# A change to a kernel

A Trainium2 kernel in raw Bass. Each change is traced through the code before it is run; then its result is given, and at the end why.

## The inputs

The reference program's inputs, by name, type and shape:

~~~text
x: float32 [2, 256, 512]
ctx_1024: float32 [2, 512, 128]
mask_SxS2_ff0: float32 [256, 512]
L0_attn_q_weight: float32 [512, 512]
L0_attn_q_scale: float32 [512]
L0_attn_k_weight: float32 [128, 512]
L0_attn_k_scale: float32 [128]
L0_attn_v_weight: float32 [128, 512]
L0_attn_v_scale: float32 [128]
L0_attn_o_weight: float32 [512, 512]
L0_attn_o_scale: float32 [512]
L0_ffn_qweight: int32 [8, 512, 16]
L0_ffn_lut4: float32 [512, 16]
L0_ffn_lut8: float32 [512, 256]
L0_ffn_bias: float32 [512]
~~~

## The kernel

This version passes the check below. Parts that the changes do not touch are left out, as marked.

~~~python
from contextlib import ExitStack
import concourse.bass as bass
from concourse import mybir
F32 = mybir.dt.float32
BF16 = mybir.dt.bfloat16
I32 = mybir.dt.int32
U8 = mybir.dt.uint8
ALU = mybir.AluOpType
ACT = mybir.ActivationFunctionType
AX = mybir.AxisListType
P = 128
B, S, D = 2, 256, 512
T2 = 512
H, G, HD = 32, 8, 16
R = H // G
N = B * S
NT = N // P
DT = D // P
QT = S // P
KV = G * HD
VW = 32
Q_PART = (0, 0, 1, 1, 0, 2)
# ... lines 23 to 28 stand in the diff
SAFE = 1e30
LUT = 16
PLANES = 4
EARLY = 2
LEAVES = 6
BITS = 32
# ... lines 35 to 44 stand in the diff
MORE_STEPS = ((G + 1, (0, 0, 6, 0, 6, 0, 0, 0, 4, 0)),
              (2 * G + 1, (0, 0, 0, 9, 0, 0, 0, 0)),
              (3 * G + 1, (0, 0, 0, 0, 0, 0, 0, 0)))
LAG = {"norm_x2": 0, "project_o": 1, "ffn": 1, "turn_x1": 1, "turn_o": 0, "turn_x2": 0, "turn_w": 0}
Q_STEPS = 5
AHEAD = 3
WARM = (28, 28)
def layer(u):
    return u // (B * G)
def batch(u):
    return u // G % B
def group(u):
    return u % G
def key_tiles(u):
    return (T2 if layer(u) else S) // P
def first_chunk(u):
    return sum(key_tiles(v) for v in range(u))
def fills(u):
    return R * QT if layer(u) else R
def row_block(u, i):
# ... lines 65 to 70 stand in the diff
        held = []
        for n in range(LUT // 2):
            place, after = (-1, 0) if n == 0 else free_at.pop(0)
# ... lines 74 to 76 left out
            while len(held) > 1 and held[-1][0] == held[-2][0]:
                level, source = held.pop()
# ... lines 79 to 85 left out
    steps, _ = table_plan()
    pace, left = {}, Q_STEPS + len(steps)
# ... lines 88 to 97 left out
        due = sum(k == "leaf" for k in kinds[:max(done + AHEAD, 0)])
# ... lines 99 to 101 left out
def kernel_body(nc, x_tok, x_T, wq_T, wkv_T, wo_T, scales_in, v_scale, o_scale,
# ... lines 103 to 125 left out
    with ExitStack() as stack:
        def sb(name, shape, dt=F32):
            return stack.enter_context(nc.sbuf_tensor(name, shape, dt))
        def sem(name):
            return stack.enter_context(nc.semaphore(name))
        ident = sb("ident", [P, P])
        ones = sb("ones", [P, P])
        xT = sb("xT", [P, DT, N])
        wqT = sb("wqT", [P, DT, D])
        wkvT = sb("wkvT", [P, DT, 2 * KV])
# ... lines 136 to 142 stand in the diff
        V2 = sb("V2", [P, B * T2 // P, G, VW])
# ... lines 144 to 150 stand in the diff
        lut = sb("lut", [P, DT, LUT])
        vo_scales = maskq[:].rearrange("p q t -> p (q t)")[:, 0:KV + D]
        planes = sb("planes", [P, DT, PLANES, WORDS], I32)
        scl = sb("scl", [P, DT + 1])
        wsum = sb("wsum", [P, DT + 1])
# ... lines 156 to 162 stand in the diff
        limit = sb("limit", [P, 4])
        guard_tmp = sb("guard_tmp", [P, 2, P])
        stats = sb("stats", [P, QT, 6])
        mv = sb("mv", [P, QT, 2])
        var = sb("var", [P, QT])
        root = sb("root", [P, 3, QT])
        def free(slot, start, size):
            return SM[:, slot].rearrange("p a t -> p (a t)")[:, start:start + size]
# ... lines 171 to 173 left out
        abs_kv = free(0, DT * (D + 2 * KV) + D, 2 * KV)
        wo_raw = free(1, 0, DT * D).rearrange("p (i o) -> p i o", i=DT)
        cT = free(1, DT * D, B * T2)
        cN = free(1, DT * D + B * T2, B * T2)
        qf = (free(2, 0, DT * S).rearrange("p (o n) -> p o n", o=DT), SM[:, 2, DT:2 * DT, S:T2])
# ... lines 179 to 197 stand in the diff
        PT = stack.enter_context(nc.psum_tensor("PT", [P, T_RING, 512], F32))
        PA = stack.enter_context(nc.psum_tensor("PA", [P, 2, 512], F32))
        PO = stack.enter_context(nc.psum_tensor("PO", [P, 512], F32))
        PM = stack.enter_context(nc.psum_tensor("PM", [P, 512], F32))
        PS = stack.enter_context(nc.psum_tensor("PS", [P, 512], F32))
        def q_psum(b, o):
            bank = 2 * b + o // 2
            return (PS[:] if bank == 3 else PT[:, bank, :])[:, (o % 2) * S:(o % 2 + 1) * S]
# ... lines 206 to 215 stand in the diff
        ld_wkv = sem("ld_wkv")
        ld_scales = sem("ld_scales")
        ld_wo = sem("ld_wo")
        ld_xn = sem("ld_xn")
        ld_ctx = sem("ld_ctx")
        ld_mask = sem("ld_mask")
        ld_lut = sem("ld_lut")
        const_ready = sem("const_ready")
# ... lines 224 to 229 left out
        signs = sem("signs")
        abs_ready = sem("abs_ready")
        sums_ready = sem("sums_ready")
        scales = sem("scales")
        wo_scaled = sem("wo_scaled")
        q_ready = sem("q_ready")
        q_out = sem("q_out")
        v_out = sem("v_out")
# ... lines 238 to 246 stand in the diff
        a_full = sem("a_full")
        sm_ready = sem("sm_ready")
        sub_done = sem("sub_done")
        t_full = sem("t_full")
        exp_done = sem("exp_done")
        pv_done = sem("pv_done")
        po_free = sem("po_free")
        pm_full = sem("pm_full")
        pm_free = sem("pm_free")
# ... lines 256 to 264 stand in the diff
        y_sent = sem("y_sent")
        block = stack.enter_context(nc.Block())
        def dma_tile(eng, dst, src, s):
            eng.dma_start(dst, src).then_inc(s, 16)
        @block.sync
        def _(sp):
            dma_tile(sp, wkv_raw, wkv_T.rearrange("(t p) n -> p t n", p=P), ld_wkv)
            dma_tile(sp, xT[:], x_T.rearrange("(t p) n -> p t n", p=P), ld_x)
            dma_tile(sp, wq_raw, wq_T.rearrange("(t p) n -> p t n", p=P), ld_wq)
            dma_tile(sp, cT, ctx_T, ld_ctx)
            dma_tile(sp, cN.rearrange("p (t d) -> p t d", d=KV), ctx.rearrange("(t p) d -> p t d", p=P), ld_ctx)
# ... lines 276 to 331 stand in the diff
            sp.wait_ge(y_sent, 16 * NT)
        @block.gpsimd
        def _(pool):
            own = [0]
            def link(ins):
                own[0] += 1
                ins.then_inc(pool_own, 1)
                pool.wait_ge(pool_own, own[0])
            nc.gpsimd.memset(ones[:], 1.0)
            link(nc.gpsimd.memset(ident[:], 0.0))
            nc.gpsimd.affine_select(out=ident[:], in_=ident[:], compare_op=ALU.not_equal, fill=1.0, base=0,
# ... lines 343 to 371 stand in the diff
            def link(ins):
                own[0] += 1
                ins.then_inc(act_own, 1)
                act.wait_ge(act_own, own[0])
# ... lines 376 to 380 left out
            nc.scalar.activation(wkvT[:], wkv_raw, ACT.Sign).then_inc(signs, 1)
            act.wait_ge(ld_wq, 16)
            nc.scalar.activation(wqT[:], wq_raw, ACT.Sign).then_inc(signs, 1)
            act.wait_ge(scales, 1)
            act.wait_ge(q_ready, 1)
            nc.scalar.activation(kf, PA[:, 0, :], ACT.Copy, scale=wsum[:, 4:5]).then_inc(q_out, 1)
            act.wait_ge(scales, 2)
            for b in range(B):
                for o in range(DT):
                    act.wait_ge(q_ready, 2 + b * (DT + 1) + (o | 1))
                    nc.scalar.activation(qf[b][:, o], q_psum(b, o), ACT.Copy,
                                         scale=wsum[:, o:o + 1]).then_inc(q_out, 1)
            act.wait_ge(ld_wo, 16)
            nc.scalar.activation(woT[:], wo_raw, ACT.Sign).then_inc(signs, 1)
            def exps(u, k):
# ... lines 396 to 407 stand in the diff
                    act.wait_ge(pm_full, u)
                nc.scalar.activation(OT, PO[:, 0:S], ACT.Copy).then_inc(po_free, 1)
            def side(what, t):
# ... lines 411 to 414 left out
                if what in ("turn_o", "turn_x2"):
                    nc.scalar.activation(oT2[t % 2], turned, ACT.Copy).then_inc(ps_free, 1)
                if what == "turn_x1":
                    if t >= 2:
                        act.wait_ge(x1_split, t - 1)
                    nc.scalar.activation(xq[:, t % 2], turned, ACT.Copy, scale=HD ** -0.5).then_inc(ps_free, 1)
                if what == "turn_w":
                    nc.scalar.activation(w_lowT[:, :, t * P:(t + 1) * P], turned, ACT.Copy).then_inc(ps_free, 1)
            def fill(o, n, where, merges_before):
                if where < 0 and o == 0:
                    act.wait_ge(ld_lut, 32)
                    act.wait_ge(q_ready, 2 + B * DT)
                if merges_before:
                    act.wait_ge(merged, merges_before)
# ... lines 429 to 437 stand in the diff
                        side(what, t)
                    for _ in range(FILL_PACE[first_chunk(u) + k]):
# ... lines 440 to 444 left out
        def _(dve):
            own = [0]
            def link(ins):
                own[0] += 1
                ins.then_inc(dve_own, 1)
                dve.wait_ge(dve_own, own[0])
            def step(ins):
                own[0] += 1
                ins.then_inc(dve_own, 1)
                value = own[0]
                yield
                dve.wait_ge(dve_own, value)
# ... lines 457 to 469 left out
            def scale(total, given, extra, out_):
                link(vec.tensor_scalar(out_, total, 1.0 / D, 1e-8, ALU.mult, ALU.max))
                return vec.scalar_tensor_tensor(out=out_, in0=out_, scalar=extra, in1=given, op0=ALU.mult, op1=ALU.mult)
# ... lines 473 to 483 left out
                def step(ins):
                    guards[0] += 1
                    ins.then_inc(guarded, 1)
                    dve.wait_ge(guarded, guards[0])
# ... lines 488 to 524 left out
            dve.wait_ge(const_ready, 1)
            dve.wait_ge(q_out, 1)
# ... lines 527 to 529 left out
                finish(split_q(n))
            link(scale(PM[:, P:P + KV], vo_scales[:, 0:KV], 1.0, sv))
# ... lines 532 to 544 stand in the diff
                vec.tensor_scalar(fits[:, 1:2], most, SAFE, None, ALU.is_lt).then_inc(scales, 2)
                dve.wait_ge(scales, 4)
                dve.reg_load(o_fits, fits[0:1, 1:2])
            def weights():
# ... lines 549 to 556 left out
                for kind, o, n, into, *source in STEPS_LOW:
# ... lines 558 to 562 left out
                    else:
                        vec.copy_predicated(inputs(place(into, o)), bit[:, o, n], inputs(place(source[0], o))).then_inc(merged, 1)
                        merges[0] += 1
                        yield
                        dve.wait_ge(merged, merges[0])
            merges = [0]
# ... lines 569 to 591 stand in the diff
                next(ready)
                tick()
                next(ready, None)
                t = batch(u) * QT
                for q in range(QT):
                    ins = vec.tensor_tensor(
# ... lines 598 to 600 left out
            def layernorm(src, dst, ready, t):
                n = len(src)
                for i in range(n):
                    ins = vec.bn_stats(stats[:, i], src[i])
                    if i == n - 1:
                        yield from step(ins)
                for i in range(n):
                    ins = vec.bn_aggr(mv[:, i], stats[:, i])
                yield from step(ins)
                v, y, guess, t1 = var[:, 0:n], root[:, 0, 0:n], root[:, 1, 0:n], root[:, 2, 0:n]
                yield from step(vec.tensor_scalar(v, mv[:, 0:n, 1], EPS, None, ALU.add))
                yield from step(vec.tensor_scalar(guess.bitcast(I32), v.bitcast(I32), 1, None, ALU.logical_shift_right))
                yield from step(vec.tensor_scalar(y.bitcast(I32), guess.bitcast(I32), -1.0, float(0x5F3759DF), ALU.mult, ALU.add))
                for _ in range(3):
                    yield from step(vec.scalar_tensor_tensor(out=t1, in0=y, scalar=-0.5, in1=y, op0=ALU.mult, op1=ALU.mult))
# ... lines 616 to 622 stand in the diff
                if what == "project_o":
                    if t == 0:
                        dve.wait_ge(ld_xn, 16)
                    dve.wait_ge(ps_full, PS_USE[(what, t)] + 1)
                    guard(o_fits, HUGE, *columns(PS[:].rearrange("p (a n) -> p a n", a=1)))
# ... lines 628 to 643 stand in the diff
                        yield from step(vec.tensor_tensor(tmp[:], O[:, t], x[:, t], ALU.add))
                        yield from layernorm([tmp[:]], [x[:, t]], x2_ready, t)
                    elif t == NT - QT:
                        sums_ = [tmp[:], xq[:, 0].rearrange("p o n -> p (o n)")]
                        for i in range(QT):
                            ins = vec.tensor_tensor(sums_[i], O[:, t + i], x[:, t + i], ALU.add)
                        yield from step(ins)
                        yield from layernorm(sums_, [x[:, t + i] for i in range(QT)], x2_ready, t)
                if what == "ffn":
# ... lines 653 to 655 left out
                    vec.tensor_tensor(tmp[:], tmp[:], ps_bank(what, t), ALU.add).then_inc(ps_free, 1)
# ... lines 657 to 659 left out
            def between():
# ... lines 661 to 665 left out
            def tick():
                next(rest, None)
# ... lines 668 to 690 stand in the diff
                    for n in range(max(STEPS[layer(u)], PACE[first_chunk(u) + k])):
                        if n < PACE[first_chunk(u) + k]:
# ... lines 693 to 702 left out
        def _(pe):
            mm = nc.tensor.matmul
            def sums(cols, total, n, ready):
                pe.wait_ge(abs_ready, ready)
                if n == 1:
                    last = mm(cols, total, ones[:, 0:1], start=True, stop=True)
                else:
                    last = mm(cols, ones[:], total, start=True, stop=True)
                return last
# ... lines 712 to 718 left out
            last.then_inc(q_ready, 1)
            sums(PM[:, DT:DT + 1], abs_kv[:, 0:KV], 1, 1)
            sums(PM[:, P:P + KV], abs_kv[:, KV:2 * KV], KV, 1).then_inc(sums_ready, 1)
            def project_q(b, tiles):
                for o in tiles:
                    for i in range(DT):
                        last = mm(q_psum(b, o), wqT[:, i, o * P:(o + 1) * P], xT[:, i, b * S:(b + 1) * S],
                                  start=(i == 0), stop=(i == DT - 1))
                    last.then_inc(q_ready, 1)
            pe.wait_ge(signs, 2)
            project_q(0, range(1))
            pe.wait_ge(scales, 1)
            for o in range(DT):
                last = sums(PM[:, o:o + 1], abs_q[:, o * P:(o + 1) * P], 1, 2)
            mm(PM[:, B_COL:B_COL + 4], ones[:], bound[:, 0:4], start=True, stop=True).then_inc(sums_ready, 1)
# ... lines 734 to 744 stand in the diff
                if i == 0:
                    if layer(u):
                        pe.wait_ge(ka2_ready, 16 * SLOTS)
                    else:
# ... lines 749 to 795 stand in the diff
                for r in range(R):
                    last = mm(PO[VW * r:VW * (r + 1), 0:S], V[:, batch(u) * key_tiles(u) + k, group(u), :],
                              PTs[:, c % PT_RING, r * S:(r + 1) * S], start=(k == 0), stop=(k == key_tiles(u) - 1),
                              tile_position=(0, VW * r))
                last.then_inc(pv_done, 1)
            def warm(bank, times):
                for _ in range(times):
                    mm(bank[:, 0:P], ones[:], ident[:], start=True, stop=True)
            def ps_claim(what, t, n):
# ... lines 805 to 817 stand in the diff
                    last = nc.tensor.transpose(PM[:, q * P:(q + 1) * P], OT[:, q * P:(q + 1) * P], ident[:])
                last.then_inc(pm_full, 1)
            def side(what, t):
# ... lines 821 to 824 left out
                if what == "turn_o":
                    pe.wait_ge(pm_free, (t // QT + 1) * G)
                if what == "turn_x1":
                    pe.wait_ge(x1_ready, t + 1)
# ... lines 829 to 834 left out
                if what == "project_o":
                    pe.wait_ge(wo_scaled, DT)
                    pe.wait_ge(ps_free, PS_USE[("turn_o", t)] + 1)
                    for i in range(DT):
                        last = mm(PS[:], tile[:, i, :], woT[:, i, :], start=(i == 0), stop=(i == DT - 1))
                elif what == "ffn":
                    turned = ("turn_x2", t if t < NT - QT else NT - 1)
                    pe.wait_ge(ps_free, max(PS_USE[turned], PS_USE[("turn_w", DT - 1)]) + 1)
# ... lines 843 to 849 stand in the diff
            for i in range(fills(0)):
# ... lines 851 to 868 stand in the diff
                        side(what, t)
            product(UNITS - 1, key_tiles(UNITS - 1) - 1)
            turn_unit(UNITS - 1)
            pe.wait_ge(exp_done, 2 * first_chunk(UNITS))
# ... lines 873 to 876 left out
def kernel(**inputs):
    import numpy as np
    import concourse.bacc as bacc
    from concourse.bass_utils import run_bass_kernel_spmd
# ... lines 881 to 893 stand in the diff
    nc = bacc.Bacc("TRN2", target_bir_lowering=False, num_devices=1)
    arrays, args = {}, []
# ... lines 896 to 903 left out
~~~

## The check

Each version is built for the chip and then run in the instruction-level simulator with its race detector on. The run must end, and the outputs must be finite and agree with the reference within bounds. A version can fail by a data race, a semaphore race, a deadlock, NaN or inf, wrong values, a read of memory that it has not written, or a refusal by the build. The simulator fills memory that was never written with NaN and refuses most reads of bytes that still belong to an earlier tile. The race detector takes semaphore waits and drains, with what follows from them, as order. Queue order serves between TensorE's matmuls and transposes, except in the row-tile case below; on another engine it does not order a compute instruction's write after an earlier compute instruction's read, whatever the distance. It also counts as data races, when nothing orders them, two engines on one PSUM bank and 32-partition quadrant, reads included; two matmuls from different row tiles of one tiling mode into one bank and quadrant; and two Pool instructions in which different Q7 cores both read or both write the same 16 partitions, the cores being counted from each operand's start partition. A wait on an engine's compute instruction covers its earlier compute instructions. Most reads of SBUF or PSUM bytes last written under another tensor's name are refused, padding included.

## Change 1, to the kernel above

~~~diff
--- before.py
+++ after.py
@@ -23,6 +23,10 @@
 K_PART = (0, 1, 0, 1, 2, 0)
 SLOTS = len(Q_PART)
 KR = SLOTS * HD
+MX_PARTS = 3
+KRM = KR + MX_PARTS
+MX_ROWS = MX_PARTS * R
+HT = P // HD
 EPS = 1e-5
 LOWEST = -3.4e38
 HUGE = 1e6
@@ -35,10 +39,14 @@
 WORDS = D // BITS
 UNITS = 2 * B * G
 SM_RING = 3
+MX_RING = 4
+L1 = B * G
+X1_KEPT = {L1 + 9: 2, L1 + 10: 3}
+ROWS_AHEAD = 2
+SCORES_AHEAD = 3
 PT_RING = 3
 T_RING = 3
 Q_SENDS = ((0, 0, 1), (0, 1, 2), (0, 2, 4), (1, 0, 4))
-Q_WRITES = (16, 32, 64, 80)
 Q_FIRST = 3
 SPREAD = (((0, 2), (4, 6)), ((0, 3), (7, 10)))
 STEPS = (4, 3)
@@ -65,6 +73,14 @@
     return i % R * QT + i // R
 def first_fill(u):
     return sum(fills(v) for v in range(u))
+def head_rows(g):
+    return slice(g * R % HT, g * R % HT + R)
+def upcoming(u):
+    if u + SCORES_AHEAD < L1:
+        return [(u + SCORES_AHEAD, i) for i in range(fills(u + SCORES_AHEAD))]
+    if L1 <= u + 2 < UNITS:
+        return [(u + 2, i) for i in range(fills(u + 2))]
+    return []
 def table_plan():
     steps, fills_, free_at, merges = [], [], [(i, 0) for i in range(LEAVES)], 0
     for o in range(DT):
@@ -136,7 +152,7 @@
         woT = sb("woT", [P, DT, D])
         x = sb("x", [P, NT, D])
         O = sb("O", [P, NT, D])
-        QA = sb("QA", [P, H, N], BF16)
+        QA = sb("QA", [P, B, HT, DT, S], BF16)
         KA1 = sb("KA1", [P, G, N], BF16)
         KA2 = sb("KA2", [P, G, B * T2], BF16)
         V1 = sb("V1", [P, NT, G, VW])
@@ -144,7 +160,8 @@
         SM = sb("SM", [P, SM_RING, R * QT, T2])
         PTs = sb("PTs", [P, PT_RING, R * S])
         maskq = sb("maskq", [P, QT, T2])
-        mx = sb("mx", [P, SM_RING, R * QT])
+        mx = sb("mx", [P, MX_RING, R * QT])
+        mx_left = sb("mx_left", [P, R * QT])
         rsum = sb("rsum", [P, QT, R, 1])
         masks = sb("masks", [P, DT, PLANES, WORDS, 8], I32)
         leaf = sb("leaf", [P, LEAVES - DT, D])
@@ -156,7 +173,7 @@
         biasb = sb("biasb", [P, D])
         oT = sb("oT", [P, DT, P])
         xq = sb("xq", [P, 2, DT, P])
-        parts = sb("parts", [P, 3, DT, P], BF16)
+        parts = sb("parts", [P, 3, DT, S], BF16)
         tmp = sb("tmp", [P, D])
         bound = sb("bound", [P, 4])
         fits = sb("fits", [P, 2], I32)
@@ -179,19 +196,23 @@
         kf = free(2, 2 * T2, N)
         abs_o = SM[:, 0, 0:D // S, S:T2]
         sv = free(2, 3 * T2, KV)
+        identb = free(2, 3 * T2 + KV, P // 2).bitcast(BF16)
+        mxb = free(2, 3 * T2 + KV + P // 2, QT * P).bitcast(BF16).rearrange("p (a q n) -> p a q n", a=2, q=QT)
+        mx_rows = SM[0:MX_ROWS, 2, DT, 0:S].bitcast(BF16).rearrange("p (a n) -> p a n", a=2)
         so = tmp[:]
         B_COL = 8
-        pt_flat = PTs[:].rearrange("p a t -> p (a t)").bitcast(BF16)
         q_parts = [flat[:, 0:3 * DT * S].rearrange("p (s o n) -> p s o n", s=3, o=DT)
-                   for flat in (pt_flat, x[:].rearrange("p t d -> p (t d)").bitcast(BF16))]
+                   for flat in (O[:].rearrange("p t d -> p (t d)").bitcast(BF16), x[:].rearrange("p t d -> p (t d)").bitcast(BF16))]
         k_parts = V2[:].rearrange("p a g v -> p (a g v)").bitcast(BF16)[:, 0:3 * N].rearrange("p (s n) -> p s n", s=3)
-        c_parts = O[:].rearrange("p a d -> p (a d)").bitcast(BF16)[:, 0:3 * B * T2].rearrange("p (s n) -> p s n", s=3)
+        c_parts = free(0, 0, DT * D).bitcast(BF16)[:, 0:3 * B * T2].rearrange("p (s n) -> p s n", s=3)
         bit = masks[:].rearrange("p o c w b -> p o c (w b)").bitcast(U8).rearrange("p o c (w b k) -> p o c w k b", w=WORDS, k=4)
         OT = wkvT[:, 0, :]
         x2T = wkvT[:, 1:3, :].rearrange("p a (b n) -> p (a b) n", n=P)
         w_low = xT
         def place(n, o):
             return w_low[:, o] if n < 0 else wqT[:, n] if n < DT else leaf[:, n - DT]
+        def by_dim(row):
+            return row.rearrange("p (o d h) -> p o h d", o=DT, d=HD)
         def inputs(row):
             return row.rearrange("p (w k b) -> p w k b", w=WORDS, k=4)
         w_lowT = wqT
@@ -206,10 +227,6 @@
         LAST_BANKS = {("turn_x2", NT - 1): PA[:, 0], ("ffn", NT - 2): PA[:, 1], ("ffn", NT - 1): PT[:, 0]}
         def ps_bank(what, t):
             return LAST_BANKS.get((what, t), PS[:])
-        dq1 = nc.dram_tensor("dq1", (B, 3, D, S), BF16, kind="Internal").ap()
-        dk1 = nc.dram_tensor("dk1", (3, KV, N), BF16, kind="Internal").ap()
-        dk2 = nc.dram_tensor("dk2", (3, KV, B * T2), BF16, kind="Internal").ap()
-        dq2 = nc.dram_tensor("dq2", (NT, 3, D, P), BF16, kind="Internal").ap()
         ld_planes = sem("ld_planes")
         ld_x = sem("ld_x")
         ld_wq = sem("ld_wq")
@@ -238,9 +255,10 @@
         q_split = sem("q_split")
         c_split = sem("c_split")
         v2_ready = sem("v2_ready")
-        dq_written = sem("dq_written")
-        dk_written = sem("dk_written")
-        dc_written = sem("dc_written")
+        mx_split = sem("mx_split")
+        rows_full = sem("rows_full")
+        rows_out = sem("rows_out")
+        rows_in = [sem(f"rows_in{i}") for i in range(2)]
         qa_ready = sem("qa_ready")
         ka1_ready = sem("ka1_ready")
         ka2_ready = sem("ka2_ready")
@@ -256,9 +274,9 @@
         ps_full = sem("ps_full")
         ps_free = sem("ps_free")
         x1_ready = sem("x1_ready")
+        x1_kept = sem("x1_kept")
         x2_ready = sem("x2_ready")
         x1_split = sem("x1_split")
-        parts_sent = sem("parts_sent")
         qa2_first = sem("qa2_first")
         qa2_rest = sem("qa2_rest")
         y_ready = sem("y_ready")
@@ -276,56 +294,33 @@
             dma_tile(sp, wo_raw, wo_T.rearrange("(t p) n -> p t n", p=P), ld_wo)
             dma_tile(sp, lut[:], lut4, ld_lut)
             dma_tile(sp, biasb[:], bias.rearrange("(a o) -> a o", a=1).broadcast_to([P, D]), ld_lut)
-            sp.wait_ge(q_split, 1)
-            dma_tile(sp, dk1.rearrange("s p n -> p s n"), k_parts, dk_written)
-            def write_q(n):
+            def send_k(ka, source, ready):
+                for s in range(SLOTS):
+                    dma_tile(sp, ka[s * HD:(s + 1) * HD, :, :], source[:, K_PART[s]], ready)
+            def send_q(n):
                 b, o0, o1 = Q_SENDS[n]
                 sp.wait_ge(q_split, 2 + n)
-                if (o0, o1) == (0, DT):
-                    dma_tile(sp, dq1[b].rearrange("s (o p) n -> p (s o) n", p=P), q_parts[b].rearrange("p s o n -> p (s o) n"), dq_written)
-                else:
-                    for o in range(o0, o1):
-                        dma_tile(sp, dq1[b, :, o * P:(o + 1) * P].rearrange("s p n -> p s n"), q_parts[b][:, :, o], dq_written)
-            def read_q(n):
-                b, o0, o1 = Q_SENDS[n]
-                feats, heads, toks = slice(o0 * P, o1 * P), slice(o0 * P // HD, o1 * P // HD), slice(b * S, (b + 1) * S)
-                sp.wait_ge(dq_written, Q_WRITES[n])
                 for s in range(SLOTS):
-                    dma_tile(sp, QA[s * HD:(s + 1) * HD, heads, toks],
-                             dq1[b, Q_PART[s], feats].rearrange("(h d) n -> d h n", d=HD), qa_ready)
-            write_q(0)
-            sp.wait_ge(dk_written, 16)
-            for s in range(SLOTS):
-                dma_tile(sp, KA1[s * HD:(s + 1) * HD, :, :], dk1[K_PART[s]].rearrange("(g d) n -> d g n", d=HD), ka1_ready)
-            read_q(0)
-            for n in range(1, Q_FIRST):
-                write_q(n)
-                read_q(n)
+                    dma_tile(sp, QA[s * HD:(s + 1) * HD, b, :, o0:o1, :], q_parts[b][:, Q_PART[s], o0:o1, :], qa_ready)
+            sp.wait_ge(q_split, 1)
+            send_k(KA1, k_parts, ka1_ready)
+            for n in range(len(Q_SENDS)):
+                send_q(n)
+            sp.wait_ge(qa_ready, 16 * SLOTS * len(Q_SENDS))
+            dma_tile(sp, x[:], x_tok.rearrange("(t p) d -> p t d", p=P), ld_xn)
             sp.wait_ge(c_split, 1)
-            dma_tile(sp, dk2.rearrange("s p n -> p s n"), c_parts, dc_written)
+            send_k(KA2, c_parts, ka2_ready)
             sp.wait_ge(scales, 4)
             dma_tile(sp, maskq[:], mask.rearrange("(t p) k -> p t k", p=P), ld_mask)
-            for n in range(Q_FIRST, len(Q_SENDS)):
-                write_q(n)
-                read_q(n)
-            dma_tile(sp, x[:], x_tok.rearrange("(t p) d -> p t d", p=P), ld_xn)
-            sp.wait_ge(dc_written, 16)
-            for s in range(SLOTS):
-                dma_tile(sp, KA2[s * HD:(s + 1) * HD, :, :], dk2[K_PART[s]].rearrange("(g d) n -> d g n", d=HD), ka2_ready)
-            def rows_of_x1(t, heads, ready):
+            def rows_of_x1(b, o0, o1, ready):
                 for s in range(SLOTS):
-                    dma_tile(sp, QA[s * HD:(s + 1) * HD, heads, t * P:(t + 1) * P],
-                             dq2[t, Q_PART[s]].rearrange("(h d) n -> d h n", d=HD)[:, heads], ready)
+                    dma_tile(sp, QA[s * HD:(s + 1) * HD, b, :, o0:o1, :], parts[:, Q_PART[s], o0:o1, :], ready)
             for b in range(B):
-                tiles = range(b * QT, (b + 1) * QT)
-                for t in tiles:
-                    sp.wait_ge(x1_split, t + 1)
-                    dma_tile(sp, dq2[t].rearrange("s (o p) n -> p (s o) n", p=P), parts[:].rearrange("p s o n -> p (s o) n"), parts_sent)
-                    sp.wait_ge(parts_sent, 16 * (t + 1))
-                    sp.wait_ge(a_full, first_fill(G * (b + 1)))
-                    rows_of_x1(t, slice(0, EARLY * R), qa2_first)
-                for t in tiles:
-                    rows_of_x1(t, slice(EARLY * R, H), qa2_rest)
+                sp.wait_ge(x1_split, QT * (b + 1))
+                sp.wait_ge(a_full, first_fill(G * (b + 1)))
+                sp.wait_ge(t_full, 2 * first_chunk(G * (b + 1)))
+                rows_of_x1(b, 0, EARLY * R * HD // P, qa2_first)
+                rows_of_x1(b, EARLY * R * HD // P, DT, qa2_rest)
             for t in range(NT):
                 sp.wait_ge(y_ready, t + 1)
                 dma_tile(sp, out[t * P:(t + 1) * P, :], O[:, t, :], y_sent)
@@ -343,29 +338,72 @@
                                     pattern=[[-1, P]], channel_multiplier=1).then_inc(const_ready, 1)
             link(nc.gpsimd.memset(V1[:], 0.0))
             nc.gpsimd.memset(V1[:, :, :, HD:HD + 1], 1.0).then_inc(const_ready, 1)
-            pool.wait_ge(ld_ctx, 32)
-            link(nc.gpsimd.tensor_copy(c_parts[:, 0], cT))
-            link(nc.gpsimd.tensor_tensor(cT, cT, c_parts[:, 0], ALU.subtract))
-            link(nc.gpsimd.tensor_copy(c_parts[:, 1], cT))
-            nc.gpsimd.tensor_tensor(c_parts[:, 2], cT, c_parts[:, 1], ALU.subtract).then_inc(c_split, 1)
-            pool.wait_ge(dk_written, 16)
-            link(nc.gpsimd.memset(V2[:], 0.0))
-            link(nc.gpsimd.memset(V2[:, :, :, HD:HD + 1], 1.0))
-            nc.gpsimd.tensor_copy(V2[:, :, :, 0:HD], cN.rearrange("p (t g d) -> p t g d", g=G, d=HD)).then_inc(v2_ready, 1)
+            pool.wait_ge(const_ready, 2)
+            nc.gpsimd.memset(KA1[KR:KRM], -1.0).then_inc(const_ready, 1)
+            pool.wait_ge(const_ready, 3)
+            link(nc.gpsimd.memset(mxb, 0.0))
+            nc.gpsimd.tensor_copy(identb, ident[:]).then_inc(const_ready, 1)
+            def split_maxima(u):
+                pool.wait_ge(sm_ready, first_fill(u + 1))
+                if u >= 2:
+                    pool.wait_ge(rows_full, u - 1)
+                split_ = [mxb[:, u % 2, :, s * R:(s + 1) * R].rearrange("p q r -> p r q") for s in range(MX_PARTS)]
+                whole = mx[:, u % MX_RING, :].rearrange("p (r q) -> p r q", q=QT)
+                left = mx_left[:].rearrange("p (r q) -> p r q", q=QT)
+                link(nc.gpsimd.tensor_copy(split_[0], whole))
+                link(nc.gpsimd.tensor_tensor(left, whole, split_[0], ALU.subtract))
+                link(nc.gpsimd.tensor_copy(split_[1], left))
+                nc.gpsimd.tensor_tensor(split_[2], left, split_[1], ALU.subtract).then_inc(mx_split, 1)
+            def send_maxima(u):
+                pool.wait_ge(rows_out, u + 1)
+                b, g = batch(u), group(u)
+                dma_tile(pool, QA[KR:KRM, b, head_rows(g), g * R // HT, :], mx_rows[:, u % 2, :], rows_in[u % 2])
+            def split_context():
+                pool.wait_ge(ld_ctx, 32)
+                pool.wait_ge(abs_ready, 2)
+                pool.wait_ge(signs, 2)
+                link(nc.gpsimd.tensor_copy(c_parts[:, 0], cT))
+                yield
+                link(nc.gpsimd.tensor_tensor(cT, cT, c_parts[:, 0], ALU.subtract))
+                yield
+                link(nc.gpsimd.tensor_copy(c_parts[:, 1], cT))
+                yield
+                nc.gpsimd.tensor_tensor(c_parts[:, 2], cT, c_parts[:, 1], ALU.subtract).then_inc(c_split, 1)
+                yield
+                pool.wait_ge(ka1_ready, 16 * SLOTS)
+                link(nc.gpsimd.memset(V2[:], 0.0))
+                yield
+                link(nc.gpsimd.memset(V2[:, :, :, HD:HD + 1], 1.0))
+                nc.gpsimd.tensor_copy(V2[:, :, :, 0:HD], cN.rearrange("p (t g d) -> p t g d", g=G, d=HD)).then_inc(v2_ready, 1)
+                yield
+                pool.wait_ge(signs, 3)
+                pool.wait_ge(scales, 4)
+                for i in range(DT):
+                    nc.gpsimd.tensor_tensor(woT[:, i, :], woT[:, i, :], so, ALU.mult).then_inc(wo_scaled, 1)
+                    yield
             def shift(u):
-                keys = key_tiles(u) * P
                 for i in range(R * QT):
-                    pool.wait_ge(sm_ready, R * QT * u + i + 1)
-                    n = row_block(u, i) if layer(u) else i
-                    row = SM[:, u % SM_RING, n, 0:keys]
-                    nc.gpsimd.tensor_scalar(row, row, -1.0, mx[:, u % SM_RING, n:n + 1], ALU.mult, ALU.add).then_inc(sub_done, 1)
-            for u in range(UNITS):
+                    pool.wait_ge(sm_ready, first_fill(u) + i + 1)
+                    n = row_block(u, i)
+                    row = SM[:, u % SM_RING, n, :]
+                    nc.gpsimd.tensor_scalar(row, row, -1.0, mx[:, u % MX_RING, n:n + 1], ALU.mult, ALU.add).then_inc(sub_done, 1)
+            between = split_context()
+            for u in range(L1):
+                split_maxima(u)
+                send_maxima(u)
+                if u >= 1:
+                    next(between, None)
+            for _ in between:
+                pass
+            def keep_x1(t):
+                pool.wait_ge(x1_ready, t + 1)
+                nc.gpsimd.tensor_copy(x[:, t].rearrange("p (o h d) -> p o h d", o=DT, d=HD), by_dim(O[:, t])).then_inc(x1_kept, 1)
+            for t in range(QT):
+                keep_x1(t)
+            for u in range(L1, UNITS):
                 shift(u)
-                if u == 0:
-                    pool.wait_ge(signs, 3)
-                    pool.wait_ge(scales, 4)
-                    for i in range(DT):
-                        nc.gpsimd.tensor_tensor(woT[:, i, :], woT[:, i, :], so, ALU.mult).then_inc(wo_scaled, 1)
+                if u in X1_KEPT:
+                    keep_x1(X1_KEPT[u])
         @block.scalar
         def _(act):
             own = [0]
@@ -396,12 +434,15 @@
                 c = first_chunk(u) + k
                 if c >= PT_RING:
                     act.wait_ge(pv_done, c - PT_RING + 1)
-                else:
-                    act.wait_ge(dq_written, Q_WRITES[Q_FIRST - 1])
                 for j in range(2):
                     act.wait_ge(t_full, 2 * c + j + 1)
                     nc.scalar.activation(PTs[:, c % PT_RING, j * 512:(j + 1) * 512], PT[:, (2 * c + j) % T_RING, :],
-                                         ACT.Exp, scale=-1.0).then_inc(exp_done, 1)
+                                         ACT.Exp, scale=-1.0 if layer(u) else 1.0).then_inc(exp_done, 1)
+            def rows(u):
+                act.wait_ge(rows_full, u + 1)
+                if u >= 2:
+                    act.wait_ge(rows_in[u % 2], 16 * (u // 2))
+                nc.scalar.activation(mx_rows[:, u % 2, :], PO[0:MX_ROWS, S:2 * S], ACT.Copy).then_inc(rows_out, 1)
             def unload(u):
                 act.wait_ge(pv_done, first_chunk(u + 1))
                 if u >= 1:
@@ -429,9 +470,13 @@
                 nc.scalar.activation(place(where, o), lut[:, o, 2 * n:2 * n + 1].broadcast_to([P, D]), ACT.Copy).then_inc(leaf_filled, 1)
             oT2 = (oT[:], x2T)
             fills_left = iter(FILLS_LOW)
+            for u in range(ROWS_AHEAD):
+                rows(u)
             for u in range(UNITS):
                 for k in range(key_tiles(u)):
                     exps(u, k)
+                    if k == 0 and u + ROWS_AHEAD < L1:
+                        rows(u + ROWS_AHEAD)
                     if k == 0 and u >= 1:
                         unload(u - 1)
                     for what, t in SIDE[first_chunk(u) + k]:
@@ -532,13 +577,13 @@
             dve.wait_ge(const_ready, 2)
             dve.wait_ge(q_ready, 2 + DT)
             for t in range(NT):
-                vec.tensor_tensor(V1[:, t, :, 0:HD], PA[:, 1, t * KV:(t + 1) * KV].rearrange("p (g d) -> p g d", g=G),
+                vec.tensor_tensor(V1[:, t, :, 0:HD], PO[:, t * KV:(t + 1) * KV].rearrange("p (g d) -> p g d", g=G),
                                   sv.rearrange("p (g d) -> p g d", g=G), ALU.mult).then_inc(v_out, 1)
             dve.wait_ge(v_out, NT)
             guard(qkv_fits, HUGE, *[V1[:, t, :, 0:HD] for t in range(NT)])
             def output_scales():
                 dve.wait_ge(sums_ready, 3)
-                link(scale(PO[:], vo_scales[:, KV:KV + D], 1.0, so))
+                link(scale(PS[:], vo_scales[:, KV:KV + D], 1.0, so))
                 link(vec.tensor_reduce(all_s, so, AX.X, ALU.add, apply_absolute_value=True))
                 link(vec.tensor_scalar(all_s, all_s, 1.0, float(D), ALU.add, ALU.mult))
                 link(vec.tensor_tensor(most, most, all_s, ALU.mult))
@@ -569,23 +614,32 @@
             def maxima(u, i):
                 f = first_fill(u) + i
                 dve.wait_ge(a_full, f + 1)
-                if u >= SM_RING:
-                    dve.wait_ge(t_full, 2 * first_chunk(u - SM_RING + 1))
+                if u >= MX_RING and i == 0:
+                    dve.wait_ge(mx_split, min(u - MX_RING + 1, L1))
                 if layer(u):
-                    if u == B * G and i == 0:
+                    if u >= L1 + SM_RING:
+                        dve.wait_ge(t_full, 2 * first_chunk(u - SM_RING + 1))
+                    if u == L1 and i == 0:
                         dve.wait_ge(ld_mask, 16)
+                        dve.wait_ge(signs, 3)
+                        dve.wait_ge(ka2_ready, 16 * SLOTS)
+                        dve.wait_ge(v2_ready, 1)
+                        dve.wait_ge(rows_in[0], 16 * L1 // 2)
+                        dve.wait_ge(rows_in[1], 16 * L1 // 2)
                     n = row_block(u, i)
                     vec.tensor_tensor_reduce(SM[:, u % SM_RING, n, :], PA[:, f % 2, :], maskq[:, n % QT, :], 1.0, LOWEST,
-                                             ALU.add, ALU.max, mx[:, u % SM_RING, n:n + 1]).then_inc(sm_ready, 1)
+                                             ALU.add, ALU.max, mx[:, u % MX_RING, n:n + 1]).then_inc(sm_ready, 1)
                     tick()
                 else:
-                    for q in range(QT):
-                        vec.tensor_scalar(SM[:, u % SM_RING, QT * i + q, 0:S], PA[:, f % 2, q * S:(q + 1) * S], 1.0, None,
-                                          ALU.mult, ALU.max, accum_out=mx[:, u % SM_RING, QT * i + q:QT * i + q + 1]).then_inc(sm_ready, 1)
-                        tick()
+                    vec.tensor_reduce(mx[:, u % MX_RING, QT * i:QT * (i + 1)], PA[:, f % 2, :].rearrange("p (q k) -> p q k", q=QT),
+                                      AX.X, ALU.max).then_inc(sm_ready, 1)
+                    tick()
+                    tick()
             def normalise(u):
                 if u == 0:
-                    dve.wait_ge(dc_written, 16)
+                    dve.wait_ge(qa_ready, 16 * SLOTS * Q_FIRST)
+                if u >= L1 and group(u) == 0:
+                    dve.wait_ge(x1_kept, QT * (batch(u) + 1))
                 dve.wait_ge(pm_full, u + 1)
                 pm = PM[:, 0:QT * P].rearrange("p (q r v) -> p q r v", q=QT, r=R)
                 ready = step(vec.reciprocal(rsum[:], pm[:, :, :, HD:HD + 1]))
@@ -616,7 +670,8 @@
                     yield from step(vec.tensor_tensor(t1, t1, v, ALU.mult))
                     yield from step(vec.scalar_tensor_tensor(out=y, in0=t1, scalar=1.5, in1=y, op0=ALU.add, op1=ALU.mult))
                 for i in range(n):
-                    vec.tensor_scalar(dst[i], src[i], mv[:, i, 0:1], y[:, i:i + 1], ALU.subtract, ALU.mult).then_inc(ready, 1)
+                    given = src[i] if len(dst[i].shape) == 2 else src[i].rearrange("p (o h d) -> p o h d", o=DT, d=HD)
+                    vec.tensor_scalar(dst[i], given, mv[:, i, 0:1], y[:, i:i + 1], ALU.subtract, ALU.mult).then_inc(ready, 1)
                 yield
                 dve.wait_ge(ready, t + n)
             def side(what, t):
@@ -628,16 +683,18 @@
                     vec.tensor_tensor(tmp[:], PS[:], x[:, t], ALU.add).then_inc(ps_free, 1)
                     yield
                     dve.wait_ge(ps_free, PS_USE[(what, t)] + 1)
-                    yield from layernorm([tmp[:]], [x[:, t]], x1_ready, t)
+                    yield from layernorm([tmp[:]], [by_dim(O[:, t])], x1_ready, t)
                 if what == "turn_x1":
                     dve.wait_ge(ps_free, PS_USE[(what, t)] + 1)
-                    if t > 0:
-                        dve.wait_ge(parts_sent, 16 * t)
+                    if t >= QT:
+                        dve.wait_ge(qa2_first, 16 * SLOTS * (t // QT))
+                        dve.wait_ge(qa2_rest, 16 * SLOTS * (t // QT))
                     src = xq[:, t % 2]
-                    yield from step(vec.tensor_copy(parts[:, 0], src))
-                    yield from step(vec.tensor_tensor(src, src, parts[:, 0], ALU.subtract))
-                    yield from step(vec.tensor_copy(parts[:, 1], src))
-                    yield vec.tensor_tensor(parts[:, 2], src, parts[:, 1], ALU.subtract).then_inc(x1_split, 1)
+                    piece = [parts[:, s, :, t % QT * P:(t % QT + 1) * P] for s in range(3)]
+                    yield from step(vec.tensor_copy(piece[0], src))
+                    yield from step(vec.tensor_tensor(src, src, piece[0], ALU.subtract))
+                    yield from step(vec.tensor_copy(piece[1], src))
+                    yield vec.tensor_tensor(piece[2], src, piece[1], ALU.subtract).then_inc(x1_split, 1)
                 if what == "norm_x2":
                     dve.wait_ge(pm_free, B * G + (t // QT + 1) * G)
                     if t < NT - QT:
@@ -668,23 +725,20 @@
             work = weights()
             now = [-1]
             rest = between()
-            dve.wait_ge(signs, 2)
-            dve.wait_ge(ld_wo, 16)
-            vec.tensor_reduce(abs_o, wo_raw.rearrange("p i (a o) -> p a o i", o=S), AX.X, ALU.add,
-                              apply_absolute_value=True).then_inc(abs_ready, 1)
-            for i in range(fills(0)):
-                maxima(0, i)
-            output_scales()
-            dve.wait_ge(signs, 3)
-            dve.wait_ge(c_split, 1)
-            dve.wait_ge(v2_ready, 1)
-            for i in range(fills(1)):
-                maxima(1, i)
+            for u in range(SCORES_AHEAD):
+                for i in range(fills(u)):
+                    maxima(u, i)
             for u in range(UNITS):
-                ahead = fills(u + 2) if u + 2 < UNITS else 0
+                ahead = upcoming(u)
+                if u == 1:
+                    dve.wait_ge(ld_wo, 16)
+                    vec.tensor_reduce(abs_o, wo_raw.rearrange("p i (a o) -> p a o i", o=S), AX.X, ALU.add,
+                                      apply_absolute_value=True).then_inc(abs_ready, 1)
+                if u == 3:
+                    output_scales()
                 for k in range(key_tiles(u)):
-                    for i in range(k * ahead // key_tiles(u), (k + 1) * ahead // key_tiles(u)):
-                        maxima(u + 2, i)
+                    for v, i in ahead[k * len(ahead) // key_tiles(u):(k + 1) * len(ahead) // key_tiles(u)]:
+                        maxima(v, i)
                     now[0] = first_chunk(u) + k
                     if k == key_tiles(u) - 1 - layer(u) and u >= 1:
                         normalise(u - 1)
@@ -734,11 +788,10 @@
             project_q(0, range(1, DT))
             for t in range(NT):
                 for i in range(DT):
-                    last = mm(PA[:, 1, t * KV:(t + 1) * KV], xT[:, i, t * P:(t + 1) * P], wkvT[:, i, KV:2 * KV],
+                    last = mm(PO[:, t * KV:(t + 1) * KV], xT[:, i, t * P:(t + 1) * P], wkvT[:, i, KV:2 * KV],
                               start=(i == 0), stop=(i == DT - 1))
             last.then_inc(q_ready, 1)
             project_q(1, range(DT))
-            sums(PO[:], abs_o, D, 3).then_inc(sums_ready, 1)
             def scores(u, i):
                 f = first_fill(u) + i
                 b, g = batch(u), group(u)
@@ -749,47 +802,61 @@
                         pe.wait_ge(ka1_ready, 16 * SLOTS)
                         sends = [n for n, (sb_, o0, o1) in enumerate(Q_SENDS) if sb_ == b and o0 <= g * R * HD // P < o1]
                         pe.wait_ge(qa_ready, 16 * SLOTS * (sends[0] + 1))
-                if layer(u) and g == 0 and i % R == 0:
-                    pe.wait_ge(qa2_first, 16 * SLOTS * (QT * b + i // R + 1))
+                if layer(u) and g == 0 and i == 0:
+                    pe.wait_ge(qa2_first, 16 * SLOTS * (b + 1))
                 if layer(u) and g == EARLY and i == 0:
-                    pe.wait_ge(qa2_rest, 16 * SLOTS * QT * (b + 1))
+                    pe.wait_ge(qa2_rest, 16 * SLOTS * (b + 1))
                 if f >= 2:
-                    pe.wait_ge(sm_ready, scored(f - 2))
+                    pe.wait_ge(sm_ready, f - 1)
                 elif f == 0:
                     pe.wait_ge(q_out, 1)
-                else:
-                    pe.wait_ge(v_out, NT)
                 if layer(u):
                     h, q = g * R + row_block(u, i) // QT, row_block(u, i) % QT
-                    last = mm(PA[:, f % 2, :], QA[0:KR, h, b * S + q * P:b * S + (q + 1) * P], KA2[0:KR, g, b * T2:(b + 1) * T2], start=True, stop=True)
+                    last = mm(PA[:, f % 2, :], QA[0:KR, b, h % HT, h // HT, q * P:(q + 1) * P], KA2[0:KR, g, b * T2:(b + 1) * T2], start=True, stop=True)
                 else:
                     for q in range(QT):
-                        last = mm(PA[:, f % 2, q * S:(q + 1) * S], QA[0:KR, g * R + i, b * S + q * P:b * S + (q + 1) * P],
+                        last = mm(PA[:, f % 2, q * S:(q + 1) * S], QA[0:KR, b, (g * R + i) % HT, g * R // HT, q * P:(q + 1) * P],
                                   KA1[0:KR, g, b * S:(b + 1) * S], start=True, stop=True)
                 last.then_inc(a_full, 1)
-            def scored(f):
-                n = first_fill(B * G)
-                return QT * (f + 1) if f < n else QT * n + f + 1 - n
-            def turn(u, k, j):
+            def turn_maxima(u):
+                pe.wait_ge(mx_split, u + 1)
+                if u == 0:
+                    pe.wait_ge(v_out, NT)
+                    pe.wait_ge(const_ready, 4)
+                else:
+                    pe.wait_ge(rows_out, u)
+                for q in range(QT):
+                    last = mm(PO[:, S + q * P:S + (q + 1) * P], mxb[:, u % 2, q, :], identb, start=True, stop=True)
+                last.then_inc(rows_full, 1)
+            def direct(u, k, j):
                 c = first_chunk(u) + k
                 n = 2 * c + j
                 if n < T_RING:
                     pe.wait_ge(q_out, 1 + B * DT)
                 else:
                     pe.wait_ge(exp_done, n - T_RING + 1)
+                b, g = batch(u), group(u)
+                if k == 0 and j == 0:
+                    pe.wait_ge(rows_in[u % 2], 16 * (u // 2 + 1))
+                mm(PT[:, n % T_RING, :], KA1[0:KRM, g, b * S + k * P:b * S + (k + 1) * P],
+                   QA[0:KRM, b, g * R % HT + 2 * j:g * R % HT + 2 * j + 2, g * R // HT, :], start=True, stop=True).then_inc(t_full, 1)
+            def turn(u, k, j):
+                c = first_chunk(u) + k
+                n = 2 * c + j
+                pe.wait_ge(exp_done, n - T_RING + 1)
                 for i in range(4 * j, 4 * j + 4):
                     if k == 0:
-                        pe.wait_ge(sub_done, R * QT * u + (i // QT + (i % QT) * R if layer(u) else i) + 1)
+                        pe.wait_ge(sub_done, R * QT * (u - L1) + i // QT + (i % QT) * R + 1)
                     last = nc.tensor.transpose(PT[:, n % T_RING, (i % 4) * P:(i % 4 + 1) * P],
                                                SM[:, u % SM_RING, i, k * P:(k + 1) * P], ident[:])
                 last.then_inc(t_full, 1)
             def product(u, k):
                 c = first_chunk(u) + k
                 pe.wait_ge(exp_done, 2 * c + 2)
-                if k == 0 and u == 0:
-                    pe.wait_ge(scales, 4)
                 if k == 0 and u >= 1:
                     pe.wait_ge(po_free, u)
+                if k == 0 and u < L1:
+                    pe.wait_ge(rows_out, min(u + ROWS_AHEAD + 1, L1))
                 V = V2 if layer(u) else V1
                 if u == B * G and k == 0:
                     pe.wait_ge(v2_ready, 1)
@@ -805,13 +872,13 @@
                 if (what, t) in LAST_BANKS:
                     return
                 if n == 0:
-                    pe.wait_ge(q_out, 1 + B * DT)
+                    pe.wait_ge(scales, 4)
                 else:
                     pe.wait_ge(ps_free, n)
             def turn_unit(u):
                 pe.wait_ge(po_free, u + 1)
                 if u == 0:
-                    pe.wait_ge(scales, 4)
+                    pe.wait_ge(v_out, NT)
                 else:
                     pe.wait_ge(pm_free, u)
                 for q in range(QT):
@@ -843,7 +910,7 @@
                     for i in range(DT):
                         last = mm(bank, tile[:, i, :], w_lowT[:, i, :], start=(i == 0), stop=(i == DT - 1))
                 else:
-                    src = {"turn_o": O, "turn_x1": x, "turn_x2": x, "turn_w": w_low}[what]
+                    src = {"turn_o": O, "turn_x1": O, "turn_x2": x, "turn_w": w_low}[what]
                     for i in range(DT):
                         last = nc.tensor.transpose(bank[:, i * P:(i + 1) * P], src[:, t, i * P:(i + 1) * P], ident[:])
                 last.then_inc(ps_full, 1)
@@ -851,18 +918,30 @@
                 scores(0, i)
             for i in range(fills(1)):
                 scores(1, i)
+            turn_maxima(0)
+            for i in range(fills(2)):
+                scores(2, i)
+            turn_maxima(1)
             for u in range(UNITS):
-                ahead = fills(u + 2) if u + 2 < UNITS else 0
+                ahead = upcoming(u)
                 for k in range(key_tiles(u)):
-                    due = list(range(k * ahead // key_tiles(u), (k + 1) * ahead // key_tiles(u)))
+                    due = ahead[k * len(ahead) // key_tiles(u):(k + 1) * len(ahead) // key_tiles(u)]
                     for j in range(2):
-                        turn(u, k, j)
-                        for i in due[j * len(due) // 2:(j + 1) * len(due) // 2]:
-                            scores(u + 2, i)
+                        if layer(u):
+                            turn(u, k, j)
+                        else:
+                            direct(u, k, j)
+                        for v, i in due[j * len(due) // 2:(j + 1) * len(due) // 2]:
+                            scores(v, i)
                     if k >= 1:
                         product(u, k - 1)
                     elif u >= 1:
                         product(u - 1, key_tiles(u - 1) - 1)
+                    if k == 0 and u + ROWS_AHEAD < L1:
+                        turn_maxima(u + ROWS_AHEAD)
+                    if u == 2 and k == 0:
+                        pe.wait_ge(q_out, 1 + B * DT)
+                        sums(PS[:], abs_o, D, 3).then_inc(sums_ready, 1)
                     if k == 1 and u >= 1:
                         turn_unit(u - 1)
                     for what, t in SIDE[first_chunk(u) + k]:
@@ -881,13 +960,15 @@
     a = {k: np.asarray(v) for k, v in inputs.items()}
     x = a["x"].reshape(N, D)
     wk, wv = a["L0_attn_k_weight"], a["L0_attn_v_weight"]
-    wkv = np.concatenate([wk, wv], axis=0)
+    def by_dim(rows):
+        return rows.reshape(-1, KV // HD, HD, *rows.shape[1:]).swapaxes(1, 2).reshape(rows.shape)
+    wkv = np.concatenate([by_dim(wk), wv], axis=0)
     ctx = a["ctx_1024"].reshape(B * T2, KV)
     lay = {
-        "x_tok": x, "x_T": x.T, "wq_T": a["L0_attn_q_weight"].T, "wkv_T": wkv.T, "wo_T": a["L0_attn_o_weight"].T,
-        "scales": np.concatenate([a[f"L0_attn_{n}_scale"].reshape(-1, P).T for n in "qk"], axis=1),
+        "x_tok": x, "x_T": x.T, "wq_T": by_dim(a["L0_attn_q_weight"]).T, "wkv_T": wkv.T, "wo_T": a["L0_attn_o_weight"].T,
+        "scales": np.concatenate([by_dim(a[f"L0_attn_{n}_scale"]).reshape(-1, P).T for n in "qk"], axis=1),
         "v_scale": a["L0_attn_v_scale"], "o_scale": a["L0_attn_o_scale"],
-        "ctx": ctx, "ctx_T": ctx.T, "mask": a["mask_SxS2_ff0"],
+        "ctx": ctx, "ctx_T": by_dim(ctx.T), "mask": a["mask_SxS2_ff0"],
         "qweight": a["L0_ffn_qweight"].reshape(-1, DT, P, WORDS).transpose(2, 1, 0, 3),
         "lut4": a["L0_ffn_lut4"].reshape(DT, P, LUT).transpose(1, 0, 2), "bias": a["L0_ffn_bias"],
     }
~~~

### Trace

1. Hunks in order.
- Constants: `MX_PARTS=3`, `KRM=99`, `MX_ROWS=12`, `HT=8`, `MX_RING=4`, `L1=16`, and the look-ahead helper `upcoming`.
- Buffers: `QA` becomes `[P,B,HT,DT,S]`, `mx` has four slots, `mx_left` is new, `parts` has width S.
- Overlays: `identb`, `mxb` and `mx_rows` sit in SM slot 2. `q_parts[0]` moves from PTs to O. `c_parts` moves from O to `free(0, 0, DT * D)`, SM slot 0.
- DRAM bounce tensors and their semaphores go. `mx_split`, `rows_full`, `rows_out`, `rows_in[2]` and `x1_kept` come.
- SP sends parts straight from SBUF to KA1, QA and KA2.
- Pool splits maxima, sends them to QA[96:99], and spreads the context split over units.
- ACT gains `rows(u)`; its exp scale is +1 in layer 0.
- DVE: V product read from PO, `output_scales` from PS, layer 0 maxima by `tensor_reduce`, `abs_o` moved to u == 1, `output_scales` to u == 3.
- PE: `turn_maxima`, `direct`, claims and look-ahead. Host: rows permuted by `by_dim`.

2. Are the layer 0 operands of the right shape? `direct` contracts 99 partitions: KA1 `[99,128]` against QA `[99,2,256]`, so 512 output columns, one bank. Rows 96..98 hold -1.0 times the three maximum parts, so PT holds score minus maximum, and exp with scale 1.0 fits. `head_rows(g)` gives rows 0..3 or 4..7; `g*R//HT` is 0 for g=0,1 and 3 for g=7. This agrees with the head index in `scores`.

3. Do the direct DMAs put features where wanted? Host `by_dim` makes row p = d*8 + h. Source `[128,o,256]` flattened is (d,h,o,n), and the destination is `[16,8,o,256]` in the same order. Maxima: source row s*4+r of 12, destination `[3,4,256]`. Counts match. Each SBUF side takes its partitions from dim 0, as the Trainium skill's DMA rules require. Whether the builder accepts unequal ranks is not printed.

4. Slot 2 layout in fp32 columns: qf[0] 0..1023, kf 1024..1535, sv 1536..1663, identb 1664..1727, mxb 1728..1983. `mx_rows` is row 4, columns 0..255, flat 2048..2303; qf[1] takes columns 256..511 of rows 4..7. All are disjoint.

5. PO is shared by products (columns 0..255) and turned maxima (256..511). Can ACT and PE meet there? On PE at u=1: product(0,1), then turn_maxima(3), which waits `rows_out` 3. ACT runs rows(3) after `rows_full` 4, then unload(0). PE product(1,0) waits `po_free` 1 and `rows_out` 4. ACT's reads therefore lie between PE's writes. The start flag of turn_maxima falls between accumulation groups. For u=15 the wait is min(18,16)=16. The bank is kept apart.

6. Is mx_rows reused safely? rows(2) waits `rows_in[0]` 16, the DMA of unit 0; direct(0) waits 16 and direct(2) waits 32. DMA 2 starts only after rows(2), hence after DMA 0 completed. No two transfers in flight share one of these semaphores.

7. O and x: normalise(0) waits `qa_ready` 288 (three sends of six) before O is overwritten. Send 3 shares that semaphore, so the count alone could mix completions; how the detector orders transfers of one queue is not printed, so this is left possible. The x load waits 384, all sends, which is full completion.

8. Slot 0 now: `c_parts = free(0, 0, DT * D).bitcast(BF16)[:, 0:3 * B * T2]`. 3*2*512 = 3072 bf16 = 1536 fp32, flat columns 0..1535. Part 0 is 0..511, part 1 is 512..1023, part 2 is 1024..1535. Earlier contents are the raw weights (lines 171 to 173 left out). Pool waits `abs_ready` 2 and `signs` 2 first, which covers ACT's Sign reads and the first two sums.

9. Who else uses slot 0? `abs_o = SM[:, 0, 0:D // S, S:T2]` is unchanged: rows 0 and 1, columns 256..511. Row a starts at flat 512*a, so these are flat 256..511 and 768..1023. The first range is the upper half of c_parts part 0 (batch 1), the second the upper half of part 1. Before the change c_parts lay in O, so nothing overlapped. Are the two uses separated in time by some wait?

10. DVE writer, at u == 1: `dve.wait_ge(ld_wo, 16)`, then `tensor_reduce(abs_o, ...).then_inc(abs_ready, 1)`. Earlier on DVE are maxima of units 0..3 (`a_full` up to 16); the `mx_split` wait begins only at unit 4. Waits for `ka2_ready` and `c_split` appear nowhere before it; `ka2_ready` is awaited only at u == L1 in maxima, and the removed `c_split` wait formerly preceded the second unit.

11. Pool writer: after split_maxima(1) and send_maxima(1), `next(between)` waits `ld_ctx` 32, `abs_ready` 2 and `signs` 2, then `tensor_copy(c_parts[:, 0], cT)`. The third `abs_ready` increment, which would mark abs_o written, is not awaited. Could PE carry an order to DVE? PE's scores of unit 3 in u=0 sit behind direct(0), which needs `rows_in[0]` 16; that Pool DMA was issued before the c_parts copy. But PE's `turn_maxima(2)` waits `mx_split` 3 before the last scores of unit 3, so DVE's write comes after Pool's copy into part 0; it can come before, during or after Pool's copy into part 1.

12. Later trips add more. Part 1 is written by Pool around u=3, and Pool does not await the third `abs_ready` increment before that write either. SP's send_k reads c_parts after `c_split`. Whichever side writes last, either the context keys of batch 1 or the output scale sums are spoiled in some schedule. Nothing orders DVE's `abs_o` write against Pool's copy into part 1: a race on SM bytes.

13. Deadlock check: Pool's woT steps wait `scales` 4, produced by DVE at u == 3 from PE's sum at u == 2. Pool reaches them at about u=7, while DVE at u == 3 needs scores to unit 5, turn_maxima(4) and direct(2), whose maxima come from Pool's earlier trips. No cycle appears.

14. Weighing: the shape, PO and rows_in handshakes hold. The `qa_ready` sharing is only possible. The overlap of `abs_o` with the moved `c_parts` is certain by address, with no wait between Pool's copy into part 1 and DVE's reduction, and it is met early, near unit 1. The expected report is a data race in SM slot 0. Wrong values could also follow, but the race detector should speak first.

Verdict before the run: it fails with a data race (chance of passing: 4 in 100).

### Result

The version failed with a semaphore race.

~~~text
SemaphoreRace: PE (I-3411) waits for semaphore $133 qa_ready >= 96, which can be met by SP (I-68) (incremented it to 16), SP (I-69) (incremented it to 32), SP (I-70) (incremented it to 48), SP (I-71) (incremented it to 64), SP (I-72) (incremented it to 80), SP (I-73) (incremented it to 96) and also by SP (I-72) (incremented it to 80), SP (I-73) (incremented it to 96), SP (I-75) (incremented it to 112), SP (I-76) (incremented it to 128), SP (I-77) (incremented it to 144), SP (I-78) (incremented it to 160): on hardware the wait may pass after either.
~~~

## Trying a fix

PE's wait for 96 is `pe.wait_ge(qa_ready, 16 * SLOTS * (sends[0] + 1))` for send 0. By count, SP's I-68 to I-73 are its six transfers. The other set has I-72, I-73 and four of send 1, I-75 to I-78, so four transfers may still be missing. Step 7 left this sharing only possible, for a later wait. The removed `write_q` and `dq_written` wait put a completed transfer behind the earlier reads before the next sends; now `send_q(n)` follows only `q_split`. Each send must wait for all earlier ones: one wait in `send_q` serves every `qa_ready` count, 288 included. The overlap found in steps 9 to 12 holds too: `abs_o`, flat columns 256..511 and 768..1023, lies in `c_parts`, 0..1535, and needs other rows.

~~~diff
--- before.py
+++ after.py
@@ -195,5 +195,5 @@
         qf = (free(2, 0, DT * S).rearrange("p (o n) -> p o n", o=DT), SM[:, 2, DT:2 * DT, S:T2])
         kf = free(2, 2 * T2, N)
-        abs_o = SM[:, 0, 0:D // S, S:T2]
+        abs_o = SM[:, 0, DT:DT + D // S, S:T2]
         sv = free(2, 3 * T2, KV)
         identb = free(2, 3 * T2 + KV, P // 2).bitcast(BF16)
@@ -301,4 +301,6 @@
                 b, o0, o1 = Q_SENDS[n]
                 sp.wait_ge(q_split, 2 + n)
+                if n:
+                    sp.wait_ge(qa_ready, 16 * SLOTS * n)
                 for s in range(SLOTS):
                     dma_tile(sp, QA[s * HD:(s + 1) * HD, b, :, o0:o1, :], q_parts[b][:, Q_PART[s], o0:o1, :], qa_ready)
~~~

Increments of a later send now come after those the PE wait counts. `abs_o` moves to flat columns 2304..2559 and 2816..3071, beyond `c_parts` and below `abs_kv` at 3584; `abs_q` likely starts at 3072. The old raw weights there are consumed before unit 1 through `signs` and `abs_ready`. The new SP waits need only transfers already issued, so no cycle arises. Left-out lines around PM, SIDE and the splits could still hide another fault. Chance of passing: 72 in 100.

The patched version passed the check.

The run confirms that the patched version builds and passes; it was not run on a chip. One wait per later send cures the race on `qa_ready`, and gives up the overlap of one send's transfers with the next. "Each send must wait for all earlier ones" is too strong: a semaphore per send would serve too. No run tested the `abs_o` move alone: its need rests on the printed addresses and waits. That the new place is free rests partly on left-out lines, which set where `abs_q` and the raw weights lie, and on the run that passed.

## Why change 1 failed

The deciding rule stands in the message, and the Trainium skill's DMA page agrees: completion is not FIFO per issuing engine, and when two DMAs in flight share a semaphore, the later one's increments can fill the count awaited for the earlier one. That page reports stale partitions read on trn2 in such a case, so on a chip too the matmul could read parts of `QA` that have not landed. Before the change, the awaited DRAM write was queued behind the earlier reads, and its full count covered what the same engines wrote before.

The trace in hindsight. Step 7 went wrong. It says "Send 3 shares that semaphore, so the count alone could mix completions" and then leaves this "possible". It looked only at the DVE wait of 288 and the SP wait of 384. No step tested `pe.wait_ge(qa_ready, 16 * SLOTS * (sends[0] + 1))` against sends 0 and 1, although that wait comes first. The loop of `send_q` calls, printed with only `q_split` waits inside, and the skill's rule of one semaphore per in-flight slot settled it. Step 6 even applied that rule to `rows_in`. Step 14 then expected a data race in SM slot 0 as the report, where the run reported a semaphore race.

The second fault, `abs_o` over `c_parts` in SM slot 0, holds on the printed addresses and waits, though no run reported it. The patched version does not have it: `abs_o` moves to rows 4 and 5 of that slot, columns 256 to 511, beyond the end of `c_parts`.

To carry over. When a change removes a wait between groups of DMAs that count on one semaphore, check for each partial-count wait whether a later group's increments can make up the number. They cannot where they are ordered after the wait, or after the increments that it counts. If they can, the wait does not prove that the first group landed.
